# A change to a kernel

A Trainium2 kernel in raw Bass. Each change is traced through the code before it is run; then its result is given, and at the end why.

## The inputs

From the reference program:

~~~python
kernel_name = 'mk_xattn_ffn_d1_seqx_r4_23e59d'
~~~

The reference program's inputs, by name, type and shape:

~~~text
x: float32 [8, 256, 256]
ctx_768: float32 [8, 256, 192]
L0_xattn_Wq: float32 [256, 256]
L0_xattn_Wk: float32 [256, 192]
L0_xattn_Wv: float32 [256, 192]
L0_xattn_Wo: float32 [256, 256]
L0_xattn_bo: float32 [256]
L0_ffn_gw: float32 [256, 32]
L0_ffn_gb: float32 [32]
L0_ffn_w1: float32 [32, 256, 128]
L0_ffn_b1: float32 [32, 128]
L0_ffn_w3: float32 [32, 256, 128]
L0_ffn_b3: float32 [32, 128]
L0_ffn_w2: float32 [32, 128, 256]
L0_ffn_b2: float32 [32, 256]
L0_ffn_sw1: float32 [256, 256]
L0_ffn_sb1: float32 [256]
L0_ffn_sw3: float32 [256, 256]
L0_ffn_sb3: float32 [256]
L0_ffn_sw2: float32 [256, 256]
L0_ffn_sb2: float32 [256]
~~~

## The kernel

This version passes the check below. Parts that the changes do not touch are left out, as marked.

~~~python
from contextlib import ExitStack
import concourse.bass as bass
from concourse import mybir
F32 = mybir.dt.float32
F32R = mybir.dt.float32r
BF16 = mybir.dt.bfloat16
I32 = mybir.dt.int32
U32 = mybir.dt.uint32
ALU = mybir.AluOpType
ACT = mybir.ActivationFunctionType
X = mybir.AxisListType.X
P = 128
BATCHES, LQ, D = 8, 256, 256
DKV = 192
HEADS, HD = 4, 64
TOKENS = BATCHES * LQ
TPB = LQ // P
TILES = TOKENS // P
KD = D // P
KC = DKV // 2
EXPERTS, INTER, TOPK = 32, 128, 4
GROUPS, GSIZE, TOPG = 8, 4, 4
SHARED = 2 * INTER
KS = SHARED // P
# ... lines 25 to 40 stand in the diff
        self.eng, self.sem, self.base, self.n, self.at = eng, sem, 0, 0, {}
    def body(self, base):
        self.base, self.n, self.at = base, 0, {}
    def did(self, ins, name):
        ins.then_inc(self.sem, 1)
        self.n += 1
        self.at[name] = self.n
    def count(self, name):
        return self.base + self.at[name]
    def need(self, name):
        self.eng.wait_ge(self.sem, self.count(name))
def spread(ap, axis, n):
    ap = ap.unsqueeze(axis)
    shape = list(ap.shape)
    shape[axis] = n
    return ap.to_broadcast(shape)
def product3(pe, y, stationary, moving, start, stop):
    for n, (w, x) in enumerate(((0, 0), (0, 1), (1, 0))):
        ins = pe.matmul(y, stationary[w], moving[x], start=start and n == 0, stop=stop and n == 2)
    return ins
def run_slots(eng, steps, slot, begin=lambda i, final=0: None):
    more, whole = steps
# ... lines 63 to 78 left out
def values(eng, regs, row, last):
    eng.load(regs, row)
    return [eng.snap(r, min_val=0, max_val=last) for r in regs]
def steps_of(eng, steps):
    return [eng.value_load(steps[0:1, n:n + 1], min_val=0, max_val=LAST - LEAST) for n in range(2)]
class TileExperts:
    def __init__(self, eng, table, lo, hi):
        self.eng, self.table, self.lo, self.e = eng, table, lo, None
        self.regs = [eng.alloc_register(f"expert{n}") for n in range(lo + UNROLL + hi)]
    def begin(self, i, final=0):
        skip = self.lo if isinstance(i, int) and i == 0 else 0
        row = self.table[0:1, 0, bass.ds(i * UNROLL + ((LEAST * UNROLL if final else 0) + skip - self.lo), len(self.regs) - skip)]
        self.e = [None] * skip + values(self.eng, self.regs[skip:], row, EXPERTS - 1)
    def of(self, u, d):
        return self.e[u + d + self.lo]
def lies(i, u, d, final):
    return not (isinstance(i, int) and i * UNROLL + u + d < 0) and not (final and u + d >= final)
def ring(i, u, d, final):
    past = LEAST if final else 0
    return i * UNROLL + (past * UNROLL + u + d), (u + d) % UNROLL, i + (past + (u + d) // UNROLL)
def build(nc, a, out):
    with ExitStack() as ctx:
        def sb(name, shape, dt=F32):
            return ctx.enter_context(nc.sbuf_tensor(name, shape, dt))
        places = {}
        def slab(name, size):
            room = sb(name, [P, size])
            places[name] = nc.sbuf_base - 4 * size
            return room
        def within(name, shape, place, first):
            return nc.alloc_sbuf_tensor_at(name, [P, *shape], F32R, offset=places[place] + 4 * first)
# ... lines 110 to 122 stand in the diff
        sw13_low = sb("sw13_low", [P, KD, 2 * SHARED], F32R)
        sw2_high = sb("sw2_high", [P, KS, D], F32R)
        sw2_low = sb("sw2_low", [P, KS, D], F32R)
        sb13 = sb("sb13", [P, 2 * KS])
        b13 = sb("b13", [P, 2, EXPERTS])
        b2 = sb("b2", [EXPERTS + 1, D])
        gw = sb("gw", [P, KD, EXPERTS])
        gb = sb("gb", [P, EXPERTS])
# ... lines 131 to 137 stand in the diff
        iota_e = sb("iota_e", [P, EXPERTS])
        region0 = sb("region0", [P, EXPERTS])
        iota_p = sb("iota_p", [P, 1])
        cw = sb("cw", [P, TILES, EXPERTS + 1])
        rstd1 = sb("rstd1", [P, TILES])
# ... lines 143 to 176 left out
        e_x = shared_in[:, 0:UNROLL * ROW].rearrange("p (r d) -> p r d", r=UNROLL)
        e_y = shared_in[:, UNROLL * ROW:UNROLL * (ROW + D)].rearrange("p (r d) -> p r d", r=UNROLL)
        E_X_CHUNKS = -(-UNROLL * ROW // (KD * LQ))
        work = slab("work", 4 * KD * D + 2 * TPB * ROW + KD * LQ)
        wq = work[:, 0:512].rearrange("p (k n) -> p k n", k=KD)
        wk = work[:, 512:1024].rearrange("p (k n) -> p k n", k=KD)
        wv = work[:, 1024:1536].rearrange("p (k n) -> p k n", k=KD)
        wo = work[:, 1536:2048].rearrange("p (k n) -> p k n", k=KD)
        n = 2048 + 2 * TPB * ROW
        xn2 = work[:, 2048:n].rearrange("p (a t d) -> p a t d", a=2, t=TPB)
        xn2T = work[:, n:n + KD * LQ].rearrange("p (k n) -> p k n", k=KD)
# ... lines 188 to 194 stand in the diff
        late0 = (EXPERTS - 2 * EC) * WALL
        assert late0 + 4608 == (EXPERTS - 2) * WALL
# ... lines 197 to 221 left out
        first = sb("first", [P, TPB * GROUPS])
# ... lines 223 to 228 left out
        keep = sb("keep", [P, TPB, GROUPS])
        keep1 = sb("keep1", [P, TPB, GROUPS])
        masked = sb("masked", [P, TPB, EXPERTS])
# ... lines 232 to 239 stand in the diff
        row_now = sb("row_now", [P, TPB, TOPK])
        slot_now = sb("slot_now", [P, 2, TPB * TOPK], U32)
# ... lines 242 to 248 stand in the diff
        e_number = sb("e_number", [P, UNROLL], U32)
        psS = ctx.enter_context(nc.psum_tensor("psS", [P, 4, 512], F32))
        psF = ctx.enter_context(nc.psum_tensor("psF", [P, 3, 512], F32))
        psG = ctx.enter_context(nc.psum_tensor("psG", [P, 512], F32))
        names = """x0_in x1_in xr_in wk_in wv_in wq_in wo_in gate_in bias_in shared_in w_in
            consts v_steps p_steps padding_ready
            norm1 xn_ready xnT_psum xnT_ready q_psum k_psum v_psum q_ready k_ready v_ready
# ... lines 256 to 267 stand in the diff
        top_ready = [sem(f"top_ready{j}") for j in range(TPB)]
        stats_ready = [sem(f"stats_ready{j}") for j in range(TPB)]
# ... lines 270 to 276 stand in the diff
        def shared_bank(c, m):
            if c == 0:
                return psS[:, 0, :] if m else psF[:, 0, :]
# ... lines 280 to 282 left out
        def proj_bank(b, j):
            last = isinstance(b, int) and b == BATCHES - 1
            return psF[:, 1 if j else 2 if last else 0, 0:D]
        block = ctx.enter_context(nc.Block())
        ds = bass.ds
        MID = (2, BATCHES - 2)
        @block.sync
        def _(sp):
            xv = a["x"].rearrange("(t p) d -> p t d", p=P)
            def context(b, par):
                sp.dma_start(ctx_now[0:KC, par], a["ctxT"][:, :, ds(b * LQ, LQ)]).then_inc(ctx_in[par], 16)
# ... lines 294 to 307 left out
            sp.dma_start(sb13[:, :], a["sb13"]).then_inc(s["shared_in"], 16)
            sp.dma_start(b2[:, :], a["b2"]).then_inc(s["shared_in"], 16)
            sp.dma_start(b13[:, :, :], a["b13"]).then_inc(s["w_in"], 16)
            def expert_weights(b):
                sp.dma_start(w[:, ds(b * EC, EC), :], a["w"][:, ds(b * EC, EC), :]).then_inc(s["w_in"], 16)
# ... lines 313 to 335 stand in the diff
            row_regs = [sp.alloc_register(f"row{r}") for r in range(UNROLL)]
            def load(i, past=0, first=0, last=UNROLL - 1):
                rows = values(sp, row_regs[first:last + 1], table[0:1, 1, ds(i * UNROLL + (past * UNROLL + first), last + 1 - first)], DISPATCH_ROWS - P)
                for r in range(first, last + 1):
# ... lines 340 to 362 stand in the diff
                with sp.If(i < more + LEAST):
                    load(i)
# ... lines 365 to 372 stand in the diff
            st.did(pool.memset(ident[:, :], 0.0), "ident0")
            st.did(pool.memset(earlier[:, :], 1.0), "earlier1")
            st.did(pool.memset(lower[:, :, :], 1.0), "lower1")
            st.need("ident0")
            pool.affine_select(out=ident[:, :], in_=ident[:, :], compare_op=ALU.not_equal, fill=1.0, base=0,
                               pattern=[[-1, P]], channel_multiplier=1).then_inc(s["consts"], 1)
            st.need("earlier1")
            pool.affine_select(out=earlier[:, :], in_=earlier[:, :], compare_op=ALU.is_gt, fill=0.0, base=0,
                               pattern=[[1, P]], channel_multiplier=-1).then_inc(s["consts"], 1)
            st.need("lower1")
            pool.affine_select(out=lower[:, :, :], in_=lower[:, :, :], compare_op=ALU.is_gt, fill=0.0, base=0,
                               pattern=[[1, GROUPS], [-1, GROUPS]], channel_multiplier=0).then_inc(s["consts"], 1)
            pool.memset(ones[:, :], 1.0).then_inc(s["consts"], 1)
            pool.memset(cw[:, :, EXPERTS:EXPERTS + 1], 1.0).then_inc(s["consts"], 1)
            def count(dst, pattern, base, step):
                return pool.iota(dst, pattern=pattern, base=base, channel_multiplier=step, allow_small_or_imprecise_dtypes=True)
# ... lines 389 to 397 stand in the diff
            rest(wk_low[0:KC], wk[0:KC], wk_high[0:KC], "wkv_split")
            pool.wait_ge(s["wkv_rounded"], 2)
            rest(wv_low[0:KC], wv[0:KC], wv_high[0:KC], "wkv_split")
            pool.wait_ge(s["bias_in"], 16)
            def split_context(b, par):
                pool.wait_ge(s["ctx_rounded"], b)
                rest(ctx_low[0:KC, par], ctx_now[0:KC, par], ctx_high[0:KC, par], "ctx_split")
            def split_chunk(c):
                pool.wait_ge(s["chunk_rounded"], c - WHOLE + 1)
                rest(xn2_low[c % 3][:, :, :], xn2T_all[:, c], xn2_high[c % 3][:, :, :], "chunk_split")
            def residual(b):
                pool.wait_ge(s["xn_ready"], b + 1)
# ... lines 410 to 427 stand in the diff
                if front:
# ... lines 429 to 446 left out
            scatter(BATCHES - 2, 0)
# ... lines 448 to 495 stand in the diff
                if not isinstance(b, int) or b >= 1:
                    act.wait_ge(s["xnT_psum"], b)
                for j in range(TPB):
                    ins = act.activation(xn[:, j, :], x[:, ds(TPB * b + j, 1), :].rearrange("p a d -> p (a d)"), ACT.Identity,
                                         scale=rstd1[:, ds(TPB * b + j, 1)], bias=nmr1[:, ds(TPB * b + j, 1)])
                ins.then_inc(s["xn_ready"], 1)
            def norm_out(b):
                act.wait_ge(s["xnT_psum"], b + 1)
                act.activation(xnT, psF[:, 2, :].rearrange("p (k n) -> p k n", k=KD), ACT.Copy).then_inc(s["xnT_ready"], 1)
            def q_out(b):
                act.wait_ge(s["q_psum"], b + 1)
                act.activation(qT, psF[:, 2, :].rearrange("p (k n) -> p k n", k=KD), ACT.Copy,
                               scale=float(HD) ** -0.5).then_inc(s["q_ready"], 1)
            def k_out(b):
                act.wait_ge(s["k_psum"], b + 1)
                act.activation(kT, psF[:, 1, :].rearrange("p (k n) -> p k n", k=KD), ACT.Copy).then_inc(s["k_ready"], 1)
            def v_out(b, par):
                act.wait_ge(s["v_psum"], b + 1)
                act.activation(v_sb[:, par], psF[:, 0, :].rearrange("p (k n) -> p k n", k=2), ACT.Copy).then_inc(s["v_ready"], 1)
# ... lines 515 to 526 left out
            def probs_out(b, j):
                act.wait_ge(s["pT_psum"], TPB * b + (j + 1))
                act.activation(pT[:, j], psS[:, 2 * j:2 * j + 2, :].rearrange("p t (h q) -> p t h q", h=HEADS), ACT.Copy).then_inc(s["pT_ready"], 1)
            def attend_out(b):
                act.wait_ge(s["attT_psum"], b + 1)
                act.activation(attT, attT_bank(b).rearrange("p (t k q) -> p t k q", t=TPB, k=KD), ACT.Copy).then_inc(s["attT_ready"], 1)
# ... lines 533 to 565 left out
            def round_chunk(c):
                act.wait_ge(s["xn2T_kept"], c + 1)
                held, nth = {3: ("q_psum", BATCHES), 4: ("pT_psum", TPB * BATCHES), 5: ("wkv_split", 2),
# ... lines 569 to 602 left out
            last = BATCHES - 1
            weights_now(0)
            for c in range(BATCHES):
# ... lines 606 to 611 left out
                if c + 2 < BATCHES:
# ... lines 613 to 617 left out
                    if c == 1:
                        norm2_keep(last)
                if c in (1, 2):
                    round_chunk(c + 5)
# ... lines 622 to 628 stand in the diff
                    act.wait_ge(s["exT_psum"], t + 1)
                    act.activation(e_xT[:, (u + 2) % 3], psS[:, u % 2, 0:D].rearrange("p (k q) -> p k q", k=KD), ACT.Copy).then_inc(s["exT_ready"], 1)
                if lies(i, u, -1, final):
# ... lines 632 to 639 stand in the diff
                    act.activation(e_g[:, u % 2, :], psS[:, 2 + u % 2, 0:P], ACT.Silu,
                                   bias=b13[:, 0, ds(tile_experts.of(u, 0), 1)]).then_inc(s["eg_ready"], 1)
            act.wait_ge(s["w_in"], 16 * (BATCHES + 1))
            act.wait_ge(s["steps_ready"], 1)
            run_slots(act, steps_of(act, steps), experts, tile_experts.begin)
        @block.tensor
        def _(pe):
# ... lines 647 to 661 left out
            def proj_k(b, par):
                parts, split = context(b, par)
                if split:
                    if isinstance(b, int) and b == 1:
                        pe.wait_ge(s["wkv_split"], 2)
                    pe.wait_ge(s["ctx_split"], b)
# ... lines 668 to 671 left out
                for m in range(KD):
                    y, cols = psF[:, 1, m * LQ:(m + 1) * LQ], slice(m * P, (m + 1) * P)
# ... lines 674 to 679 left out
            def proj_v(b, par):
                parts, split = context(b, par)
                for t in range(2):
                    y, rows = psF[:, 0, t * D:(t + 1) * D], slice(t * P, (t + 1) * P)
# ... lines 684 to 731 left out
            def norm2_T(b, par):
                if not isinstance(b, int) or b >= 1:
                    pe.wait_ge(s["rank_taken"], b + 1)
# ... lines 735 to 746 left out
            def ranks(b):
                pe.wait_ge(s["chosen_ready"], b + 1)
                pe.matmul(psG[:, 0:32], earlier[:, :], chosen[:, 0, :], start=True, stop=True)
# ... lines 750 to 756 stand in the diff
                        pe.wait_ge(s["xn2T_kept"], c + 1)
                    else:
                        pe.wait_ge(s["chunk_split"], c - WHOLE + 1)
                    if c >= 2:
                        pe.wait_ge(s["sh_ready"], KS * (c - 1))
                for n in range(2):
                    cols = slice(n * SHARED + m * P, n * SHARED + (m + 1) * P)
# ... lines 764 to 771 left out
            def shared_down(c, par):
# ... lines 773 to 782 left out
                else:
                    pe.wait_ge(s["hs_split"], c - WHOLE + 1)
                if c >= 2:
                    pe.wait_ge(s["sh_added"], c - 1)
                elif c == 1:
                    pe.wait_ge(s["x1_ready"], TPB * BATCHES)
                for j in range(TPB):
                    y = psF[:, c % 2, j * D:(j + 1) * D]
                    rows = slice(j * P, (j + 1) * P)
# ... lines 792 to 856 left out
            last = BATCHES - 1
# ... lines 858 to 907 left out
        def _(dve):
# ... lines 909 to 965 left out
            dve.tensor_copy(base[:, :], region0[:, :]).then_inc(s["rank_taken"], 1)
# ... lines 967 to 974 left out
            def route_groups(b):
# ... lines 976 to 980 left out
                sv = by_group(score)
# ... lines 982 to 984 left out
                st.did(dve.tensor_tensor(first[:, :], hi2[:, :, 0], hi2[:, :, 1], ALU.max), "first")
# ... lines 986 to 992 left out
            def route_keep(b):
                st.need("gscore")
                other, own = spread(gscore[:, :, :], 2, GROUPS), spread(gscore[:, :, :], 3, GROUPS)
# ... lines 996 to 1005 left out
                st.did(dve.tensor_scalar(keep[:, :, :], grank[:, :, :], TOPG - 0.5, None, ALU.is_lt), "keep")
                dve.tensor_scalar(keep1[:, :, :], grank[:, :, :], TOPG - 0.5, 1.0, ALU.is_lt, ALU.subtract).then_inc(s["groups_kept"], 1)
# ... lines 1008 to 1010 left out
            def route_others(b):
                st.need("kept")
                dve.tensor_tensor(by_group(masked), by_group(masked), spread(keep1[:, :, :].rearrange("p t g -> p (t g)"), 2, GSIZE),
                                  ALU.add).then_inc(s["masked_ready"], 1)
# ... lines 1015 to 1022 left out
            def route_number():
                st.need(f"topi{TPB - 1}")
# ... lines 1025 to 1032 stand in the diff
                    ins = dve.tensor_reduce(chosen[:, :, :], onehot[:, :, :, :].rearrange("p t k e -> p t e k"), X, ALU.add)
                st.did(ins, "chosen")
            def route_weights(par):
                st.need("chosen")
                dve.tensor_tensor(xn2[:, par, :, D:D + EXPERTS], score[:, :, :], chosen[:, :, :], ALU.mult).then_inc(s["chosen_ready"], 1)
            def rank_rows(b):
                dve.wait_ge(s["rank_psum"], b + 1)
# ... lines 1040 to 1048 stand in the diff
            def rank_sum():
                st.need(f"picked{TPB - 1}")
                st.did(dve.tensor_reduce(row_now[:, :, :], picked[:, :, :, :], X, ALU.add), "rows")
            def rank_out(par):
                st.need("rows")
                dve.tensor_copy(slot_now[:, par, :], row_now[:, :, :].rearrange("p t k -> p (t k)")).then_inc(s["slots_ready"], 1)
# ... lines 1055 to 1057 left out
            def attend_take(b, j):
                st.need("prcp")
                dve.wait_ge(s["att_psum"], TPB * b + (j + 1))
                dve.tensor_tensor(att[:, j, :].rearrange("p (h l d) -> p l h d", l=2, d=HD),
                                  psF[:, 2 - j, 0:D].rearrange("p (h l d) -> p l h d", l=2, d=HD),
                                  spread(prcp[:, j, :].rearrange("p (l h) -> p l h", l=2), 3, HD), ALU.mult).then_inc(s["att_ready"], 1)
            def rows_of(b, j):
                return x[:, ds(TPB * b + j, 1), :].rearrange("p a d -> p (a d)")
            def residual(b, j):
                dve.wait_ge(s["res_ready"], b + 1)
                dve.wait_ge(s["proj_psum"], TPB * b + (j + 1))
                dve.tensor_tensor(rows_of(b, j), proj_bank(b, j), rows_of(b, j), ALU.add).then_inc(s["x1_ready"], 1)
            def norm2(b, par, tail):
# ... lines 1071 to 1108 left out
                newton_wyy(n, tmp)
                newton_root(n, tmp, rstd2[:, :])
# ... lines 1111 to 1122 stand in the diff
                    rank_out(1 - par)
            def shared_hidden(c):
                for m in range(KS):
                    dve.wait_ge(s["sh_silu"], KS * c + (m + 1))
                    dve.scalar_tensor_tensor(hs[:, c % 2, m, :], shared_bank(c, m)[:, LQ:2 * LQ], sb13[:, KS + m:KS + m + 1], hs[:, c % 2, m, :],
                                             ALU.add, ALU.mult).then_inc(s["sh_ready"], 1)
# ... lines 1129 to 1133 left out
            def shared_add(c):
                dve.wait_ge(s["sh_out_psum"], c + 1)
                xt = x[:, TPB * c:TPB * c + TPB, :]
                dve.tensor_tensor(xt, psF[:, c % 2, :].rearrange("p (t d) -> p t d", t=TPB), xt, ALU.add).then_inc(s["sh_added"], 1)
# ... lines 1138 to 1171 left out
            last = BATCHES - 1
# ... lines 1173 to 1188 left out
            route_weights(1)
            shared_add(2)
# ... lines 1191 to 1197 stand in the diff
            rank_out(1)
            shared_add(3)
            shared_hidden(5)
            split_hidden(5)
            dve.wait_ge(s["rank_taken"], BATCHES + 1)
# ... lines 1203 to 1208 left out
            st.did(dve.tensor_copy(cnt[:, 0, PAD:], cnti[:, :]), "prefix0")
            k, cur, n = 1, 0, 0
            while k < EXPERTS:
                st.need(f"prefix{n}")
                n += 1
                st.did(dve.tensor_tensor(cnt[:, 1 - cur, PAD:], cnt[:, cur, PAD:], cnt[:, cur, PAD - k:PAD + EXPERTS - k], ALU.add), f"prefix{n}")
                k, cur = 2 * k, 1 - cur
            ends, other, expert, row = cnt[:, cur, PAD:], cnt[:, 1 - cur, PAD:], cols[:, 2:3], cols[:, 3:4]
            tile0 = cnt[:, 2, PAD:]
            st.need(f"prefix{n}")
            st.did(dve.tensor_scalar(begun[:, :], iota_e[0:1, 2 * (LEAST + 1):2 * (LAST + 1)], float(HALF_STEP), ends[0:1, EXPERTS - 1:EXPERTS], ALU.mult, ALU.is_lt), "begun")
            st.did(dve.tensor_scalar(other, ends, iota_p[:, 0:1], None, ALU.is_le), "before")
            st.need("begun")
            st.did(dve.tensor_reduce(begun_sums[:, :], begun[:, :].rearrange("p (i h) -> p h i", h=2), X, ALU.add), "begun sums")
            st.did(dve.scalar_tensor_tensor(tile0, ends, -float(P), base[:, :], ALU.mult, ALU.add), "tile0")
            st.need("before")
            st.did(dve.tensor_reduce(expert, other, X, ALU.add), "expert")
            st.need("begun sums")
            dve.tensor_copy(steps[:, :], begun_sums[:, :]).then_inc(s["steps_ready"], 1)
            st.need("expert")
            st.did(dve.tensor_scalar(other, iota_e[:, :], expert, None, ALU.is_equal), "own")
            st.did(dve.tensor_scalar(row, expert, EXPERTS - 0.5, float(P), ALU.is_lt, ALU.mult), "rows")
            dve.tensor_scalar(cols[:, 0:1], expert, EXPERTS - 1.0, None, ALU.min).then_inc(s["table_cols"], 1)
            st.need("own")
            st.did(dve.tensor_tensor(other, other, tile0, ALU.mult), "tile0 of own")
            st.need("tile0 of own")
            st.did(dve.tensor_reduce(cnt[:, 2, 0:1], other, X, ALU.add), "begin")
            st.need("begin")
            dve.scalar_tensor_tensor(cols[:, 1:2], row, iota_p[:, 0:1], cnt[:, 2, 0:1], ALU.mult, ALU.add).then_inc(s["table_cols"], 1)
            for c in range(4, BATCHES):
                shared_add(c)
# ... lines 1240 to 1246 stand in the diff
                    dve.wait_ge(s["eg_ready"], t + 1)
                    dve.scalar_tensor_tensor(e_mT[:, (u + 1) % 2, :], psS[:, 2 + (u + 1) % 2, P:2 * P], b13[:, 1, ds(tile_experts.of(u, -1), 1)],
                                             e_g[:, (u + 1) % 2, :], ALU.add, ALU.mult).then_inc(s["em_ready"], 1)
                if lies(i, u, 1, final):
# ... lines 1251 to 1253 left out
                    dve.tensor_copy(e_w[:, (u + 1) % 3, :], w[:, ds(tile_experts.of(u, 1), 1), :].rearrange("p a n -> p (a n)")).then_inc(s["ew_ready"], 1)
                if lies(i, u, -2, final):
# ... lines 1256 to 1267 stand in the diff
def kernel(**inputs):
    import numpy as np
# ... lines 1270 to 1296 left out
~~~

## The check

Each version is built for the chip and then run in the instruction-level simulator with its race detector on. The run must end, and the outputs must be finite and agree with the reference within bounds. A version can fail by a data race, a semaphore race, a deadlock, NaN or inf, wrong values, a read of memory that it has not written, or a refusal by the build. The simulator fills memory that was never written with NaN and refuses most reads of bytes that still belong to an earlier tile.

## Change 1, to the kernel above

~~~diff
--- before.py
+++ after.py
@@ -25,16 +25,18 @@
 EPS = 1e-5
 REGION = P + TOKENS
 DISPATCH_ROWS = EXPERTS * REGION
-ROW = D + EXPERTS + 1
+ROW = D + 2 * EXPERTS
 UNROLL = 6
 HALF_STEP = UNROLL // 2
 SLOT_TILES = -(-((TOKENS * TOPK + EXPERTS * (P - 1)) // P) // UNROLL) * UNROLL
 LAST = SLOT_TILES // UNROLL - 1
 LEAST = -(-(TOKENS * TOPK // P) // UNROLL) - 2
-OUT_ROWS = TOKENS + P
+OUT_ROWS = TOKENS
+SHARES = TOPK * TOKENS
+GROUPED = (2, 2, 2, 2, 2, 2, 2, 1, 1)
 PAD = EXPERTS // 2
 WHOLE = 3
-STEP_COUNT = 40
+STEP_COUNT = 41
 RSQRT_MAGIC = 0x5F3759DF
 class Steps:
     def __init__(self, eng, sem):
@@ -110,13 +112,13 @@
         def sem(name):
             return ctx.enter_context(nc.semaphore(name))
         dispatch = nc.dram_tensor("dispatch", [DISPATCH_ROWS, ROW], F32, kind="Internal").ap()
-        odd_sums = nc.dram_tensor("odd_sums", [OUT_ROWS, D], F32, kind="Internal").ap()
-        sums = (out, odd_sums)
+        shares = nc.dram_tensor("shares", [SHARES + P, D], F32, kind="Internal").ap()
         W13 = KD * 2 * INTER
         EC = EXPERTS // BATCHES
         WALL = W13 + D
         w_slab = slab("w", EXPERTS * WALL)
         w = w_slab[:, :].rearrange("p (e n) -> p e n", e=EXPERTS)
+        y_all = w_slab[:, 0:TILES * TOPK * D].rearrange("p (t n) -> p t n", t=TILES)
         x = sb("x", [P, TILES, D])
         xn2T_all = sb("xn2T_all", [P, BATCHES, KD, LQ])
         sw13_high = sb("sw13_high", [P, KD, 2 * SHARED], F32R)
@@ -131,7 +133,9 @@
         bo = sb("bo", [P, D])
         ident = sb("ident", [P, P])
         padding = sb("padding", [P, ROW])
-        token = sb("token", [P, TILES])
+        token4 = sb("token4", [P, TILES])
+        landed = sb("landed", [1, 1])
+        numbered = sb("numbered", [P, TOPK - 1, P], BF16)
         earlier = sb("earlier", [P, P], BF16)
         ones = sb("ones", [P, P], BF16)
         lower = sb("lower", [P, GROUPS, GROUPS])
@@ -188,7 +192,8 @@
         e_xT = work[:, 0:768].rearrange("p (r k s) -> p r k s", r=3, k=KD)
         e_g = work[:, 768:1024].rearrange("p (r n) -> p r n", r=2)
         e_mT = work[:, 1024:1280].rearrange("p (r n) -> p r n", r=2)
-        e_meta = work[:, 2048:2048 + UNROLL * EXPERTS].rearrange("p (r n) -> p r n", r=UNROLL)
+        e_meta = work[:, 2048:2048 + UNROLL]
+        e_weight, e_index = e_x[:, :, D:D + EXPERTS], e_x[:, :, D + EXPERTS:ROW]
         hs_ctx = sb("hs_ctx", [P, 2 * 2 * LQ])
         ctx_now = hs_ctx[:, :].rearrange("p (a k n) -> p a k n", a=2, k=2)
         hs = hs_ctx[:, :].rearrange("p (a k n) -> p a k n", a=2, k=KS)
@@ -232,8 +237,8 @@
         top = sb("top", [P, TPB, 8])
         topi = sb("topi", [P, TPB, 8], U32)
         topf = sb("topf", [P, TPB, TOPK])
-        onehot = sb("onehot", [P, TPB, TOPK, EXPERTS])
-        picked = sb("picked", [P, TPB, TOPK, EXPERTS])
+        onehot = sb("onehot", [P, TPB, TOPK, EXPERTS], BF16)
+        picked = slab("picked", TPB * TOPK * EXPERTS)[:, :].rearrange("p (t k e) -> p t k e", t=TPB, k=TOPK)
         chosen = sb("chosen", [P, TPB, EXPERTS], BF16)
         base = sb("base", [P, EXPERTS])
         rowof = sb("rowof", [P, TPB, EXPERTS])
@@ -242,7 +247,7 @@
         cnt = sb("cnt", [P, 3, PAD + EXPERTS])
         cnti = sb("cnti", [P, EXPERTS], I32)
         cols = sb("cols", [P, 4])
-        table = sb("table", [1, 2, P], I32)
+        table = nc.alloc_sbuf_tensor_at("table", [1, 2, P], I32, offset=places["picked"])
         begun = sb("begun", [1, 2 * (LAST - LEAST)])
         begun_sums = sb("begun_sums", [1, 2])
         steps = sb("steps", [1, 2], I32)
@@ -256,12 +261,12 @@
             scores_psum nmax_ready probs_ready pT_psum pT_ready att_psum att_ready attT_psum
             attT_ready proj_psum res_ready x1_ready xn2_ready xn2T_psum xn2T_ready xn2T_kept
             gate_psum gate_max gate_exp groups_kept masked_ready chosen_ready rank_psum rank_taken slots_ready
-            cw_kept copy_ready steps_ready table_cols table_psum table_ready padding_in
+            cw_kept steps_ready table_cols table_psum table_ready padding_in
             sh_psum sh_silu sh_ready cw_copied cwT_psum cwT_ready sh_out_psum sh_added
-            x2_stored sums_cleared wkv_rounded wkv_split ctx_rounded ctx_split
+            wkv_rounded wkv_split ctx_rounded ctx_split
             weights_rounded weights_split chunk_rounded chunk_split hs_split
             ew_ready exT_psum exT_ready eh_psum eg_ready em_ready ey_psum
-            meta_copied out_done""".split()
+            meta_copied shares_landed y_summed out_done""".split()
         s = {n: sem(n) for n in names}
         scattered = sem("scattered")
         ctx_in = [sem(f"ctx_in{i}") for i in range(2)]
@@ -270,7 +275,8 @@
         rows_in = [sem(f"rows_in{r}") for r in range(UNROLL)]
         ey_ready = [sem(f"ey_ready{r}") for r in range(UNROLL)]
         added = [sem(f"added{r}") for r in range(UNROLL)]
-        CONSTS = 13
+        shares_in = [sem(f"shares_in{g}") for g in range(len(GROUPED))]
+        CONSTS = 16
         def wait_apart(eng, semaphore, value):
             eng.wait_ge(s["consts"], 1)
             eng.wait_ge(semaphore, value)
@@ -313,23 +319,15 @@
             fronts = dispatch.rearrange("(e r) d -> r e d", e=EXPERTS)[0:P]
             def expert_padding(b):
                 sp.dma_start(fronts[:, ds(b * EC, EC), :], spread(padding[:, :], 1, EC)).then_inc(s["padding_in"], 16)
-            odd_tiles = odd_sums.rearrange("(t p) d -> p t d", p=P)
-            def clear_sums(b):
-                sp.dma_start(odd_tiles[:, ds(TPB * b, TPB), :], spread(padding[:, 0:D], 1, TPB)).then_inc(s["sums_cleared"], 16)
             sp.wait_ge(s["padding_ready"], 2)
             expert_padding(0)
             expert_padding(1)
-            clear_sums(0)
-            clear_sums(1)
-            sp.dma_start(out[TOKENS:, :], padding[:, 0:D]).then_inc(s["sums_cleared"], 16)
-            sp.dma_start(odd_sums[TOKENS:, :], padding[:, 0:D]).then_inc(s["sums_cleared"], 16)
             with sp.Fori(1, BATCHES // 2) as i:
                 for u in range(2):
                     sp.wait_ge(s["v_psum"], 2 * i + (u - 1))
                     context(2 * i + u, u)
                     expert_weights(2 * i + (u - 2))
                     expert_padding(2 * i + u)
-                    clear_sums(2 * i + u)
             sp.wait_ge(s["v_psum"], BATCHES)
             LATER = EXPERTS - 2
             sp.dma_start(w[:, EXPERTS - 2 * EC:LATER, :], a["w"][:, EXPERTS - 2 * EC:LATER, :]).then_inc(s["w_in"], 16)
@@ -340,23 +338,14 @@
                     if not isinstance(i, int):
                         sp.wait_ge(s["meta_copied"], i * UNROLL + (past * UNROLL + r - UNROLL + 1))
                     sp.dma_start(e_x[:, r, :], dispatch[ds(rows[r - first], P), :]).then_inc(rows_in[r], 16)
-            ov = out[0:TOKENS, :].rearrange("(t p) d -> p t d", p=P)
-            def store(c):
-                sp.wait_ge(s["sh_added"], c + 1)
-                sp.dma_start(ov[:, ds(TPB * c, TPB), :], x[:, ds(TPB * c, TPB), :]).then_inc(s["x2_stored"], 16)
-            with sp.Fori(0, WHOLE) as c:
-                store(c)
+            sp.wait_ge(s["sh_added"], WHOLE)
             sp.wait_ge(s["weights_split"], 2)
             sp.dma_start(w[:, LATER:, :], a["w"][:, LATER:, :]).then_inc(s["w_in"], 16)
-            with sp.Fori(WHOLE, BATCHES - 2) as c:
-                store(c)
             sp.wait_ge(s["padding_in"], 16 * BATCHES)
             sp.wait_ge(scattered, 16 * TPB * TOPK * BATCHES)
             sp.wait_ge(s["chunk_split"], E_X_CHUNKS - WHOLE)
             sp.wait_ge(s["table_ready"], 1)
             load(0)
-            store(BATCHES - 2)
-            store(BATCHES - 1)
             sp.wait_ge(s["steps_ready"], 1)
             more, whole = steps_of(sp, steps)
             with sp.Fori(1, LAST) as i:
@@ -365,8 +354,19 @@
             load(more, LEAST, 0, HALF_STEP - 1)
             with sp.If(whole >= more):
                 load(more, LEAST, HALF_STEP, UNROLL - 1)
-            sp.wait_ge(s["x2_stored"], 16 * BATCHES)
-            sp.wait_ge(s["sums_cleared"], 16 * (BATCHES + 2))
+            sp.wait_ge(s["shares_landed"], 1)
+            sv = shares[0:SHARES, :].rearrange("(t p k) d -> p t (k d)", p=P, k=TOPK)
+            ov = out.rearrange("(t p) d -> p t d", p=P)
+            t = 0
+            for g, n in enumerate(GROUPED):
+                sp.dma_start(y_all[:, t:t + n, :], sv[:, t:t + n, :]).then_inc(shares_in[g], 16)
+                t += n
+            t = 0
+            for g, n in enumerate(GROUPED):
+                sp.wait_ge(s["y_summed"], g + 1)
+                sp.dma_start(ov[:, t:t + n, :], x[:, t:t + n, :]).then_inc(s["out_done"], 16)
+                t += n
+            sp.wait_ge(s["out_done"], 16 * len(GROUPED))
         @block.gpsimd
         def _(pool):
             st = Steps(pool, s["p_steps"])
@@ -389,9 +389,14 @@
             count(iota_e[:, :], [[1, EXPERTS]], 0, 0).then_inc(s["consts"], 1)
             count(region0[:, :], [[REGION, EXPERTS]], P, 0).then_inc(s["consts"], 1)
             count(iota_p[:, :], [[0, 1]], 0, 1).then_inc(s["consts"], 1)
-            count(token[:, :], [[P, TILES]], 0, 1).then_inc(s["consts"], 1)
-            pool.memset(padding[:, 0:ROW - 1], 0.0).then_inc(s["padding_ready"], 1)
-            count(padding[:, ROW - 1:ROW], [[0, 1]], TOKENS, 1).then_inc(s["padding_ready"], 1)
+            count(token4[:, :], [[TOPK * P, TILES]], 0, TOPK).then_inc(s["consts"], 1)
+            pool.memset(padding[:, 0:D + EXPERTS], 0.0).then_inc(s["padding_ready"], 1)
+            count(padding[:, D + EXPERTS:ROW], [[0, EXPERTS]], SHARES, 1).then_inc(s["padding_ready"], 1)
+            st.did(pool.memset(numbered[:, :, :], 0.0), "numbered0")
+            st.need("numbered0")
+            for k in range(1, TOPK):
+                pool.affine_select(out=numbered[:, k - 1, :], in_=numbered[:, k - 1, :], compare_op=ALU.not_equal, fill=float(k), base=0,
+                                   pattern=[[-1, P]], channel_multiplier=1).then_inc(s["consts"], 1)
             def rest(low, whole, high, done):
                 pool.tensor_tensor(low, whole, high.bitcast(F32), ALU.subtract).then_inc(s[done], 1)
             pool.wait_ge(s["wkv_rounded"], 1)
@@ -410,18 +415,18 @@
                 pool.tensor_tensor(x[:, ds(TPB * b, TPB), :], x[:, ds(TPB * b, TPB), :],
                                    spread(bo[:, :], 1, TPB), ALU.add).then_inc(s["res_ready"], 1)
             def scatter(b, par):
-                nth = b + 1
+                last, nth = 16 * TPB * TOPK * b, b + 1
+                if not isinstance(b, int):
+                    last, nth = (pool.snap(pool.to_reg(v), min_val=1) for v in (last, nth))
+                wait_apart(pool, s["slots_ready"], nth)
                 if not isinstance(b, int) or b >= 1:
-                    pool.wait_ge(scattered, 16 * TPB * TOPK * b)
-                pool.wait_ge(s["slots_ready"], nth)
-                pool.tensor_copy(cw[:, ds(TPB * b, TPB), 0:EXPERTS], xn2[:, par, :, D:D + EXPERTS]).then_inc(s["cw_kept"], 1)
-                pool.tensor_copy(xn2[:, par, :, ROW - 1:ROW].rearrange("p t a -> p (t a)"), token[:, ds(TPB * b, TPB)]).then_inc(s["copy_ready"], 1)
-                wait_apart(pool, s["copy_ready"], nth)
+                    pool.wait_ge(scattered, last)
                 for j in range(TPB):
                     for k in range(TOPK):
                         pool.indirect_dma_start(
                             dispatch, bass.IndirectOffsetOnAxis(ap=slot_now[:, par, j * TOPK + k:j * TOPK + k + 1], axis=0),
                             xn2[:, par, j, :], None).then_inc(scattered, 16)
+                pool.tensor_copy(cw[:, ds(TPB * b, TPB), 0:EXPERTS], xn2[:, par, :, D:D + EXPERTS]).then_inc(s["cw_kept"], 1)
             def step(b, par, front, tail2):
                 if tail2:
                     scatter(b - 2, par)
@@ -448,48 +453,35 @@
             split_chunk(6)
             split_chunk(7)
             scatter(BATCHES - 1, 1)
-            pool.wait_ge(s["x2_stored"], 16 * BATCHES)
-            pool.wait_ge(s["sums_cleared"], 16 * (BATCHES + 2))
-            def counts(i, past=0):
-                n = i + past
-                if isinstance(i, int):
-                    return n + 1, n * 16, n * 16 + 16
-                return [pool.snap(pool.to_reg(v), min_val=1) for v in (n + 1, n * 16, n * 16 + 16)]
-            def combine(u, nth, before, during):
+            def nth_of(i, past=0):
+                n = i + (past + 1)
+                return n if isinstance(i, int) else pool.snap(pool.to_reg(n), min_val=1)
+            def combine(u, nth):
                 wait_apart(pool, ey_ready[u], nth)
-                if u >= 2:
-                    pool.wait_ge(added[u - 2], during)
-                elif not isinstance(before, int):
-                    pool.wait_ge(added[u - 2 + UNROLL], before)
-                pool.indirect_dma_start(sums[u % 2], bass.IndirectOffsetOnAxis(ap=e_number[:, u:u + 1], axis=0), e_y[:, u, :], None,
-                                        compute_op=ALU.add).then_inc(added[u], 16)
+                pool.indirect_dma_start(shares, bass.IndirectOffsetOnAxis(ap=e_number[:, u:u + 1], axis=0), e_y[:, u, :],
+                                        None).then_inc(added[u], 16)
             def all_added(tiles):
                 for r in range(UNROLL):
                     pool.wait_ge(added[r], more * 16 + 16 * (LEAST + (1 if r < tiles else 0)))
-            done = counts(0)
             for u in range(UNROLL):
-                combine(u, *done)
+                combine(u, nth_of(0))
             pool.wait_ge(s["steps_ready"], 1)
             more, whole = steps_of(pool, steps)
             with pool.Fori(1, LAST) as i:
                 with pool.If(i < more + LEAST):
-                    done = counts(i)
+                    nth = nth_of(i)
                     for u in range(UNROLL):
-                        combine(u, *done)
-            done = counts(more, LEAST)
+                        combine(u, nth)
+            nth = nth_of(more, LEAST)
             for u in range(HALF_STEP):
-                combine(u, *done)
+                combine(u, nth)
             with pool.If(whole < more):
                 all_added(HALF_STEP)
             with pool.Else():
                 for u in range(HALF_STEP, UNROLL):
-                    combine(u, *done)
+                    combine(u, nth)
                 all_added(UNROLL)
-            HALF = TOKENS // 2
-            for n in range(2):
-                pool.dma_start(out[n * HALF:(n + 1) * HALF, :], odd_sums[n * HALF:(n + 1) * HALF, :], accum_op=ALU.add,
-                               max_dma_last_dim=16 * D).then_inc(s["out_done"], 16)
-            pool.wait_ge(s["out_done"], 32)
+            pool.memset(landed[:, :], 0.0).then_inc(s["shares_landed"], 1)
         @block.scalar
         def _(act):
             def norm(b):
@@ -622,7 +614,7 @@
                 if c == 5:
                     act.wait_ge(s["table_psum"], 1)
                     act.activation(table[0:1, :, :], psG[0:1, 0:2 * P].rearrange("p (a t) -> p a t", a=2), ACT.Copy).then_inc(s["table_ready"], 1)
-            tile_experts = TileExperts(act, table, 0, 0)
+            tile_experts = TileExperts(act, table, 1, 0)
             def experts(i, u, final=0):
                 if lies(i, u, 2, final):
                     t, _, _ = ring(i, u, 2, final)
@@ -632,8 +624,9 @@
                     t, r, n = ring(i, u, -1, final)
                     if not isinstance(n, int) or n >= 1:
                         act.wait_ge(added[r], n * 16)
-                    act.activation(e_meta[:, r, :], e_x[:, r, D:ROW - 1], ACT.Copy)
-                    act.activation(e_number[:, r:r + 1], e_x[:, r, ROW - 1:ROW], ACT.Copy).then_inc(s["meta_copied"], 1)
+                    own = ds(tile_experts.of(u, -1), 1)
+                    act.activation(e_meta[:, r:r + 1], e_weight[:, r, own], ACT.Copy)
+                    act.activation(e_number[:, r:r + 1], e_index[:, r, own], ACT.Copy).then_inc(s["meta_copied"], 1)
                 if lies(i, u, 0, final):
                     t, _, _ = ring(i, u, 0, final)
                     act.wait_ge(s["eh_psum"], t + 1)
@@ -750,7 +743,11 @@
                 pe.matmul(psG[:, 32:64], earlier[:, :], chosen[:, 1, :], start=True, stop=False)
                 pe.matmul(psG[:, 32:64], ones[:, :], chosen[:, 0, :], start=False, stop=True)
                 pe.matmul(psG[:, 64:96], ones[:, :], chosen[:, 0, :], start=True, stop=False)
-                pe.matmul(psG[:, 64:96], ones[:, :], chosen[:, 1, :], start=False, stop=True).then_inc(s["rank_psum"], 1)
+                pe.matmul(psG[:, 64:96], ones[:, :], chosen[:, 1, :], start=False, stop=True)
+                index = psG[:, 128:128 + TPB * EXPERTS]
+                for k in range(1, TOPK):
+                    pe.matmul(index, numbered[:, k - 1, :], onehot[:, :, k, :], start=(k == 1), stop=False)
+                pe.matmul(index, ident[:, :], spread(token4[:, ds(TPB * b, TPB)], 2, EXPERTS), start=False, stop=True).then_inc(s["rank_psum"], 1)
             def shared_up(c, m):
                 if m == 0:
                     if c < WHOLE:
@@ -1025,8 +1022,10 @@
                 st.did(dve.tensor_copy(topf[:, :, :], topi[:, :, 0:TOPK]), "topf")
             def route_onehot():
                 st.need("topf")
-                st.did(dve.tensor_tensor(onehot[:, :, :, :].rearrange("p t k e -> p (t k) e"), spread(iota_e[:, :], 1, TPB * TOPK),
-                                         spread(topf[:, :, :].rearrange("p t k -> p (t k)"), 2, EXPERTS), ALU.is_equal), "onehot")
+                with nc.allow_low_precision("zeros and ones"):
+                    ins = dve.tensor_tensor(onehot[:, :, :, :].rearrange("p t k e -> p (t k) e"), spread(iota_e[:, :], 1, TPB * TOPK),
+                                            spread(topf[:, :, :].rearrange("p t k -> p (t k)"), 2, EXPERTS), ALU.is_equal)
+                st.did(ins, "onehot")
             def route_chosen():
                 st.need("onehot")
                 with nc.allow_low_precision("zeros and ones"):
@@ -1040,9 +1039,11 @@
                 dve.wait_ge(s["rank_taken"], b + 1)
                 st.did(dve.tensor_tensor(rowof[:, :, :], psG[:, 0:TPB * EXPERTS].rearrange("p (t e) -> p t e", t=TPB),
                                          spread(base[:, :], 1, TPB), ALU.add), "rowof")
-            def rank_base():
+            def rank_base(par):
                 st.need("rowof")
-                dve.tensor_tensor(base[:, :], psG[:, 64:64 + EXPERTS], base[:, :], ALU.add).then_inc(s["rank_taken"], 1)
+                st.did(dve.tensor_tensor(base[:, :], psG[:, 64:64 + EXPERTS], base[:, :], ALU.add), "base")
+                dve.tensor_copy(xn2[:, par, :, D + EXPERTS:ROW],
+                                psG[:, 128:128 + TPB * EXPERTS].rearrange("p (t e) -> p t e", t=TPB)).then_inc(s["rank_taken"], 1)
             def rank_pick(j):
                 st.need("rowof")
                 st.did(dve.tensor_tensor(picked[:, j], onehot[:, j], spread(rowof[:, j, :], 1, TOPK), ALU.mult), f"picked{j}")
@@ -1111,12 +1112,13 @@
                 st.need("root")
                 if not isinstance(b, int) or b >= 2:
                     dve.wait_ge(scattered, 16 * TPB * TOPK * (b - 1))
+                    dve.wait_ge(s["cw_kept"], b - 1)
                 for j in range(TPB):
                     dve.tensor_scalar(xn2[:, par, j, 0:D], rows_of(b, j), mv2[:, j, 0:1], rstd2[:, j:j + 1], ALU.subtract,
                                       ALU.mult).then_inc(s["xn2_ready"], 1)
                 if tail:
                     rank_rows(b - 1)
-                    rank_base()
+                    rank_base(1 - par)
                     rank_pick(0)
                     rank_pick(1)
                     rank_sum()
@@ -1191,7 +1193,7 @@
             shared_hidden(4)
             split_hidden(4)
             rank_rows(last)
-            rank_base()
+            rank_base(1)
             rank_pick(0)
             rank_pick(1)
             rank_sum()
@@ -1240,7 +1242,7 @@
                 if c + 2 < BATCHES:
                     shared_hidden(c + 2)
                     split_hidden(c + 2)
-            tile_experts = TileExperts(dve, table, 2, 1)
+            tile_experts = TileExperts(dve, table, 1, 1)
             def experts(i, u, final=0):
                 if lies(i, u, -1, final):
                     t, _, _ = ring(i, u, -1, final)
@@ -1256,12 +1258,22 @@
                     t, r, n = ring(i, u, -2, final)
                     dve.wait_ge(s["ey_psum"], t + 1)
                     dve.wait_ge(s["meta_copied"], t + 1)
-                    dve.tensor_scalar(e_y[:, r, :], psF[:, 2, 0:D] if (u + 1) % 2 else psG[:, 0:D], e_meta[:, r, ds(tile_experts.of(u, -2), 1)], None,
+                    dve.tensor_scalar(e_y[:, r, :], psF[:, 2, 0:D] if (u + 1) % 2 else psG[:, 0:D], e_meta[:, r:r + 1], None,
                                       ALU.mult).then_inc(ey_ready[r], 1)
             dve.wait_ge(s["table_ready"], 1)
             dve.wait_ge(s["w_in"], 16 * (BATCHES + 1))
             dve.wait_ge(s["steps_ready"], 1)
             run_slots(dve, steps_of(dve, steps), experts, tile_experts.begin)
+            t = 0
+            for g, n in enumerate(GROUPED):
+                y, xt = y_all[:, t:t + n, :], x[:, t:t + n, :]
+                t += n
+                dve.wait_ge(shares_in[g], 16)
+                st.did(dve.tensor_tensor(y[:, :, 0:2 * D], y[:, :, 0:2 * D], y[:, :, 2 * D:4 * D], ALU.add), f"pairs{g}")
+                st.need(f"pairs{g}")
+                st.did(dve.tensor_tensor(y[:, :, 0:D], y[:, :, 0:D], y[:, :, D:2 * D], ALU.add), f"sums{g}")
+                st.need(f"sums{g}")
+                dve.tensor_tensor(xt, y[:, :, 0:D], xt, ALU.add).then_inc(s["y_summed"], 1)
 _OUT = (BATCHES, LQ, D)
 def _halves(w):
     return w.reshape(2, w.shape[0] // 2, -1).transpose(1, 0, 2)
~~~

### Trace

**Step 1. Hunks in order.**
- Constants: `ROW` 289→320, `OUT_ROWS` 2048, `SHARES` 8192, `GROUPED`, `STEP_COUNT` 41.
- DRAM `shares` [8320, 256] replaces `odd_sums`; `y_all` views the `w` slab.
- `token4`, `landed` and `numbered` (bf16) are new. `e_meta` shrinks to six columns; `e_weight`/`e_index` view `e_x`.
- `onehot` becomes bf16; `table` aliases `picked`.
- Semaphores: `copy_ready`, `x2_stored`, `sums_cleared` go; `shares_landed`, `y_summed`, `shares_in` come; `CONSTS` 16.
- SP: no clears or stores; a tail loads shares and stores `x`.
- Pool: new constants, reordered `scatter`, a plain-write `combine`, a `landed` memset.
- ACT: `TileExperts` lo=1; metadata copied at the expert's column.
- PE: an index group in psG[:, 128:192].
- DVE: `rank_base(par)` copies the index, a new `cw_kept` wait, a share-summing tail.

**Step 2. Space and views.**
In bytes per partition: `work` +496, `padding` +124, `numbered` +768, `landed` at most a small pad, `onehot` −512, `table` −1024. The sum is about −116, so space does not grow. `y_all` needs 16·4·256 = 16384 floats of the slab's 32·768 = 24576. `e_x` covers 1920 floats, still four 512-float chunks, so `E_X_CHUNKS` stays 4. `e_y` ends at 3456, still in chunk 6. `table` takes 2·128·4 = 1024 bytes, exactly `picked`'s 1024.

**Step 3. Does `table` overwrite live `picked`?**
The last `picked` read is `rank_sum` on DVE. DVE later increments `table_cols`, PE produces `table_psum`, and ACT waits `table_psum` before writing. The chain orders it.

**Step 4. Index arithmetic.**
`numbered[k-1]` is k times the identity: zeros, a `need("numbered0")`, then a fill where p = j. The group begins with `start=(k == 1)`, adds k=2 and k=3, then `ident` times broadcast `token4`, with start False. The Trainium skill's PSUM page says a first matmul clears written bits over the bank, not data, so the finished rank groups keep their values. Token 2047 in slot 3 gives 8188+3 = 8191. An unchosen expert's column holds 4·token, but only the own expert's column is read. The view `(t p k) d` gives row 4(128t+p)+k, which agrees. Values 0–3 are exact in bf16 and the token term is fp32. The output is [P,64] and the moving operand [P,2,32]: 64 columns each.

**Step 5. Constants and step counts.**
Three counted `affine_select`s raise 13 to 16. `"base"` is one new step per DVE body, 40→41. `rank_taken` moves to the copy, the last psG reader, and DVE is a strict FIFO, so the following wait covers `base` as well.

**Step 6. Is `onehot` overwritten while PE reads it?**
PE reads it in `ranks(b)`. DVE's `rank_rows(b)` waits `rank_psum`, and `rank_pick` of that batch still reads `onehot`, so the next `route_onehot` must follow. Closed by the `rank_psum` wait.

**Step 7. xn2 and scatter.**
`norm2(2)` waits scattered ≥ 128 and `cw_kept` ≥ 1, so batch 0 has left half 0. At b=5 the waits are 512 and 4; at b=7 they are 768 and 6. `rank_base(1-par)` for b−1 reuses the half of b−3, already clear. The index copy precedes `rank_out` on DVE, whose `slots_ready` Pool awaits. The late `cw` copy reads xn2 columns D onward, while `e_meta` takes work columns 2048–2053, that is d 0–5 of half 0: disjoint. The first three now-unneeded waits on `copy_ready` went together with its increment.

**Step 8. Zero in a value with `min_val=1`?**
`last` is 128·b. If the rolled loop starts with scatter(0), it holds 0 against a declared minimum of 1. The loop lines are left out, and so is whether `snap` checks. A wait for 0 passes either way and the value is only a wait count; a small risk remains.

**Step 9. Expert registers.**
ACT has 1+6 = 7 registers. At i=0 it reads six from 0; at i=1 seven from 5; `of(u,-1)` is e[u], reaching e[6] in a drained tail. DVE has 8: `of(5,1)` is e[7]. It no longer uses −2, since the e_y multiply takes `e_meta[:, r:r+1]`. Reuse of `e_meta`, `e_number` is held by ACT's `added[r] >= n*16`.

**Step 10. Unordered share writes.**
Real rows 0–8191 are each named once. Padding rows are different. An expert with c tokens begins its first tile at front row 128−pad, so each such tile writes SHARES+128−pad … SHARES+127. Two experts' first tiles, two or three apart, both name SHARES+127. The old `added[u-2]` waits are gone; only the six-deep ring orders tiles, so tiles t and t+3 may write row 8319 with no order. Both values are 0 times a finite product, and rows 8192 up are never read. Numerically it is harmless, yet as addresses it is a write-write overlap. Within one DMA the rows are distinct. The eight indirect writes of one scatter batch are likewise unordered on `dispatch`, though on different rows; whether the detector resolves rows of an indirect write is not shown. This stays the chief open risk.

**Step 11. The tail.**
Pool waits every `added[r]`, then the memset increments `shares_landed`; SP waits it before loading into `w`. All `w` reads by DVE precede the last `ey_ready`, so the overwrite is ordered. Group sizes sum to 16. Each load has its own semaphore, and DVE waits 16 on it. Pair sum, full sum and add to `x` are separated by `need`. SP waits `y_summed` g+1, stores, and waits 144 = 16·9. `x` holds the shared result because `shared_add(7)` precedes on DVE. Every row of `out` is stored.

**Step 12. Removed store waits.**
`sp.wait_ge(s["sh_added"], WHOLE)` keeps the guard on the late weight region. Pool no longer needs `x2_stored`, as no accumulation reaches `out`. Load(0) still follows padding, scattered, chunk split and table.

**Step 13. Weighing.**
Counts, shapes, values and buffer lifetimes close. No fault is certain on the printed lines. The ranked risks are the unordered writes to discarded padding rows (a race if rows of indirect writes are compared), then the zero with `min_val=1`. The riskiest read, `shares` into `y_all`, is closed by `sp.wait_ge(s["shares_landed"], 1)`. A pass is the narrow forecast.

Verdict before the run: it passes the check (chance of passing: 60 in 100).

### Result

The version failed with a data race.

~~~text
RaceCondition: Single-core race (core 0)
WRITE(shares) without proper synchronization with prior op WRITE(shares) that updates added0 to 16, but this WRITE only waited on added0 >= 0. Both are SDMA packets (numbered per (queue, engine) ring, over the whole run, in the order their producers registered them): prior is packet #64 on SWDGE queue 0 (qPoolDynamic) engine 0; current is packet #67 on SWDGE queue 0 (qPoolDynamic) engine 3: different SDMA engines of one queue, and nothing but a waited semaphore orders packets across engines. Remedy: wait the earlier DMA's semaphore before issuing the later one, or keep every packet of one dest [cut]
Prior Instruction I-715 :  PL DMACopy out=[dt.float32@shares_set:[[256, 8320], [1, 256]]] in=[dt.float32@xn2T_all_set+1920:[[4096, 128], [1, 256]], dt.uint32@e_number_set:[[6, 128], [1, 1]], R[Pool_last_index_713]] queue=qPoolDynamic mode=Copy oob_is_err=True cce_op=AluOpType.bypass single_packet=False ant_dge_precooked=False  update:S[added0]+=16
Current Instruction I-730 :  PL DMACopy out=[dt.float32@shares_set:[[256, 8320], [1, 256]]] in=[dt.float32@xn2T_all_set+2688:[[4096, 128], [1, 256]], dt.uint32@e_number_set+3:[[6, 128], [1, 1]], R[Pool_last_index_728]] queue=qPoolDynamic mode=Copy oob_is_err=True cce_op=AluOpType.bypass single_packet=False ant_dge_precooked=False  update:S[added3]+=16
~~~

## Trying a fix

Step 10 found this. I-715 and I-730 are `combine(0)` and `combine(3)`, whose padding rows in `shares` overlap; the later waited only for `added0 >= 0`. A repair needs distinct padding rows per expert, and waits before empty final tiles, which share column 31's rows.

~~~diff
--- before.py
+++ after.py
@@ -113,5 +113,5 @@
             return ctx.enter_context(nc.semaphore(name))
         dispatch = nc.dram_tensor("dispatch", [DISPATCH_ROWS, ROW], F32, kind="Internal").ap()
-        shares = nc.dram_tensor("shares", [SHARES + P, D], F32, kind="Internal").ap()
+        shares = nc.dram_tensor("shares", [SHARES + EXPERTS * P, D], F32, kind="Internal").ap()
         W13 = KD * 2 * INTER
         EC = EXPERTS // BATCHES
@@ -392,5 +392,5 @@
             count(token4[:, :], [[TOPK * P, TILES]], 0, TOPK).then_inc(s["consts"], 1)
             pool.memset(padding[:, 0:D + EXPERTS], 0.0).then_inc(s["padding_ready"], 1)
-            count(padding[:, D + EXPERTS:ROW], [[0, EXPERTS]], SHARES, 1).then_inc(s["padding_ready"], 1)
+            count(padding[:, D + EXPERTS:ROW], [[P, EXPERTS]], SHARES, 1).then_inc(s["padding_ready"], 1)
             st.did(pool.memset(numbered[:, :, :], 0.0), "numbered0")
             st.need("numbered0")
@@ -475,4 +475,6 @@
             nth = nth_of(more, LEAST)
             for u in range(HALF_STEP):
+                if u:
+                    all_added(u)
                 combine(u, nth)
             with pool.If(whole < more):
@@ -480,4 +482,6 @@
             with pool.Else():
                 for u in range(HALF_STEP, UNROLL):
+                    if u > HALF_STEP:
+                        all_added(u)
                     combine(u, nth)
                 all_added(UNROLL)
~~~

Column e now holds SHARES + 128e + p, at most 12287, exact in fp32 and inside 12288 rows. Only an expert's first tile reads its front, so real tiles never overlap. At most two empty tiles end the last half step, at u 1, 2, 4 or 5, and `all_added(u)` orders them after every earlier write. SBUF is unchanged. The added waits count only issued writes; a second, hidden race in the tail is the main risk. Chance of passing: 77 in 100.

The patched version passed the check.

The patched version passed; it was not run on a chip. It cures the fault: the index change separates experts' padding rows, and `all_added(u)` orders idle tiles. The waits also hold back real tiles at u 1, 2, 4 and 5 of the last step, giving up their overlap. The forecast's "Only an expert's first tile reads its front" is false for expert 0, whose front idle tiles also read. No run tested either half alone. The try's "A repair needs distinct padding rows per expert" is too strict: waits that order the tiles whose rows coincide would also remove the race (not run).

## Why change 1 failed

The rule comes from the message and the Trainium skill's DMA page: only a waited completion semaphore orders packets on different engines of one queue. Before the change all padding also went to shared rows, but the `added` waits ordered the tiles of each `sums` buffer. Only the check objects. On a chip the collision should leave the outputs right: the colliding rows carry zero-weighted products, and `sv = shares[0:SHARES]` never reads them (not run).

The trace in hindsight. Step 10 found the fault, down to tiles t and t+3 and row 8319. Step 13 then ranked it first among the risks and still forecast a pass. The check fails any data race and exempts neither equal nor unread values, so harmlessness could not close it.

Step 10 left open whether the detector compares rows of indirect writes. The kernel before the change points to an answer: its eight `indirect_dma_start` calls per batch into `dispatch` have no wait between them and pass, which fits a comparison by rows. Rows that do coincide are then a conflict.

Step 10 also missed the idle tiles. `ALU.is_lt, ALU.mult` with `float(P)` leaves their row at 0, so each reads expert 0's front and, in the failing version, names all 128 padding rows. Distinct rows per expert do not part them: all read column 31. Two idle tiles could still meet each other, or a nearby first tile of expert 31, which is why the patched version also waits.

Step 7 speaks of "first three now-unneeded waits on `copy_ready`". The diff removes one, `wait_apart(pool, s["copy_ready"], nth)`.

To carry over. When ordered accumulating DMAs become unordered plain scatters, check that padding and idle tiles also get unique destination rows or a wait between them. Two unordered writes to one discarded row still fail a race check, whatever values they carry.
